# A change to a kernel

A Trainium2 kernel in raw Bass. Each change is traced through the code before it is run; then its result is given, and at the end why.

## The inputs

From the reference program:

~~~python
kernel_name = 'mk_cond_seq_d4_seqx_r4_b946c6'
~~~

The reference program's inputs, by name, type and shape:

~~~text
x: float32 [4, 512, 256]
cond_1024: float32 [4, 256]
L0_cond_norm1_w: float32 [256]
L0_cond_film1_w: float32 [256, 512]
L0_cond_film1_b: float32 [512]
L0_cond_q_w: float32 [256, 256]
L0_cond_q_b: float32 [256]
L0_cond_k_w: float32 [256, 256]
L0_cond_k_b: float32 [256]
L0_cond_v_w: float32 [256, 256]
L0_cond_v_b: float32 [256]
L0_cond_proj_w: float32 [256, 256]
L0_cond_proj_b: float32 [256]
L0_cond_norm2_w: float32 [256]
L0_cond_film2_w: float32 [256, 512]
L0_cond_film2_b: float32 [512]
L0_cond_mlp_w1: float32 [256, 1024]
L0_cond_mlp_b1: float32 [1024]
L0_cond_mlp_w2: float32 [1024, 256]
L0_cond_mlp_b2: float32 [256]
L1_cond_mat_qkv_w: float32 [768, 256]
L1_cond_q_bias: float32 [256]
L1_cond_v_bias: float32 [256]
L1_cond_scale_mul: float32 [1, 16, 1, 1]
L1_cond_proj_w: float32 [256, 256]
L1_cond_proj_b: float32 [256]
L1_cond_ada_w: float32 [1536, 256]
L1_cond_ada_b: float32 [1536]
L1_cond_fc1_w: float32 [1024, 256]
L1_cond_fc1_b: float32 [1024]
L1_cond_fc2_w: float32 [256, 1024]
L1_cond_fc2_b: float32 [256]
L2_cond_Wqkv: float32 [256, 768]
L2_cond_bqkv: float32 [768]
L2_cond_Wproj: float32 [256, 256]
L2_cond_bproj: float32 [256]
L2_cond_W1: float32 [256, 1024]
L2_cond_b1: float32 [1024]
L2_cond_W2: float32 [1024, 256]
L2_cond_b2: float32 [256]
L2_cond_Wt: float32 [256, 1536]
L2_cond_bt: float32 [1536]
L2_cond_g1: float32 [256]
L2_cond_be1: float32 [256]
L2_cond_g2: float32 [256]
L2_cond_be2: float32 [256]
L3_cond_ln_g: float32 [256]
L3_cond_ln_b: float32 [256]
L3_cond_Wg: float32 [256, 256]
L3_cond_bg: float32 [256]
L3_cond_Wb: float32 [256, 256]
L3_cond_bb: float32 [256]
L3_cond_Wqkv: float32 [768, 256]
L3_cond_bqkv: float32 [768]
L3_cond_Wp: float32 [256, 256]
L3_cond_bp: float32 [256]
L3_cond_W1: float32 [1024, 256]
L3_cond_b1: float32 [1024]
L3_cond_W2: float32 [256, 1024]
L3_cond_b2: float32 [256]
~~~

## The kernel

This version passes the check below. Parts that the changes do not touch are left out, as marked.

~~~python
from contextlib import ExitStack
import concourse.bass as bass
from concourse import mybir
F32 = mybir.dt.float32
F32R = mybir.dt.float32r
ALU = mybir.AluOpType
ACT = mybir.ActivationFunctionType
AX_X = mybir.AxisListType.X
LAYERS, BATCH, TOK, DIM, HID = 4, 4, 512, 256, 1024
HEADS, HD = 16, 16
P = 128
CH = DIM // P
TT = TOK // P
MT = HID // P
UNITS = HEADS // 4
JOBS = LAYERS * BATCH
TICKS = UNITS * TT
LEAD = 6
SHIFT_BACK = 4
RING = 7
PROBS = 12
BLK = 64
KS = BLK - 1
EPS = (1e-6, 1e-6, 1e-5, 1e-5)
SCALE = (DIM ** -0.5, 1.0, HD ** -0.5, 1.0)
C_Q, C_K, C_V, C_B1, C_MB, C_G, C_BE, N_COL = 0, 2, 4, 6, 14, 22, 26, 30
R_PB, R_FB, R_LB, POST_ROWS = 0, DIM, 2 * DIM, 3 * DIM
GATE_ROWS = 2 * DIM
LAYER_ROWS = POST_ROWS + GATE_ROWS
R_QK, R_SM, HEAD_ROWS = 0, 2 * DIM, 2 * DIM + HEADS
def layer(j):
    return j // BATCH
def batch(j):
    return j % BATCH
def multi(j):
    return layer(j) > 0
def bounded(j):
    return layer(j) == 1
def paired(kind, u):
    return layer(u // UNITS) == (1 if kind == "scores" else LAYERS - 1)
def direct(j):
    return layer(j) in (0, LAYERS - 1)
CODE = {"s": "scores", "m": "max", "a": "av", "t": "shift", "g": "gmax", "u": "shift1", "K": "stack", "C":
# ... lines 44 to 60 left out
    if kind in ("load_mod", "modrow", "mod"):
        return [(l, i) for l in layers for i in range(mod_rows(l))]
    if kind in ("load_w1", "load_qkv"):
# ... lines 64 to 69 left out
    if kind in ("scores0", "soft0", "pT0"):
        return [(j, t) for j in range(BATCH) for t in range(TT)]
    if kind in ("qktok", "qkss", "qknorm"):
        return [(j, t) for j in many[:BATCH] for t in range(TT)]
    if kind in ("qkroot", "qkrs", "gmax", "shift1"):
        return [(j, i) for j in many[:BATCH] for i in range({"gmax": 16, "shift1": 2}.get(kind, 1))]
    if kind in ("final", "store", "gatefix"):
# ... lines 77 to 81 left out
def mod_rows(l):
    return 2 if l < LAYERS - 1 else 1
TURNS = (
# ... lines 85 to 124 left out
def plan_steps():
    turn = {kind: iter(sequence(kind)) for kind in CODE.values()}
    plan = []
    for token in " ".join(TURNS).split():
        code = token.rstrip("0123456789")
        for _ in range(int(token[len(code):] or 1)):
            plan.append((CODE[code], *next(turn[CODE[code]])))
    return plan
PLAN = plan_steps()
RINGED = ("hT1", "v", "qktok", "q", "k", "max", "shift", "gmax", "shift1", "oT1", "oT2", "proj", "hT2", "fc1",
          "fc2a", "fc2", "gate", "modrow", "mod", "pT0", "fold", "scores", "scores0")
NTH, USE, USES = {}, {}, []
# ... lines 137 to 151 left out
PIECES = [s for s in PLAN if s[0].startswith("split")]
EARLY = [("split_qkv", 0, i) for i in range(3)] + [("split_wp", 0, 0)] + [("hT1", 0, i) for i in range(CH)]
WARM, WARM_Q = 12, 5
# ... lines 155 to 174 left out
def nth(kind, a, i=0):
    return NTH[(kind, a, i)]
def use(kind, a, i=0):
    return USE[(kind, a, i)] + 1
def cond_blocks_kernel(nc, x, cond, cols, rows, wqkv, wp, w1, w2, wmod, wgate, out):
    x_v = x.rearrange("b (t p) d -> p b t d", p=P)
    out_v = out.rearrange("b (t p) d -> p b t d", p=P)
    with ExitStack() as ctx:
        def sb(name, shape, dt=F32):
            return ctx.enter_context(nc.sbuf_tensor(name, shape, dt))
        def over(name, shape):
            return nc.alloc_sbuf_tensor_at(name, shape, F32, offset=nc.sbuf_base - 4 * shape[1] * shape[2])
        def rounded(name, shape, back):
            return nc.alloc_sbuf_tensor_at(name, shape, F32R, offset=nc.sbuf_base - back)
        def sem(name):
            return ctx.enter_context(nc.semaphore(name))
        X = sb("X", [P, BATCH * TT, DIM])
        unit = sb("unit", [P, P], F32R)
        ident = unit[:, :].bitcast(F32)
        colv = sb("colv", [P, LAYERS, N_COL])
        rowp = sb("rowp", [P, POST_ROWS])
        rowg = sb("rowg", [BATCH, GATE_ROWS])
        rowh = sb("rowh", [P, HEAD_ROWS])
        condT = sb("condT", [P, CH, BATCH])
        condS = sb("condS", [P, CH, BATCH])
        smrow = rowh[:, R_SM:R_SM + HEADS]
        raised = colv[0:64, 1, C_Q:C_Q + 1]
        of_head = colv[:, LAYERS - 1, C_B1:C_B1 + 4]
        wqkv_h = sb("wqkv_h", [P, CH, 3 * DIM], F32R)
        wqkv_l = sb("wqkv_l", [P, CH, 3 * DIM], F32R)
        wp_h = sb("wp_h", [P, CH, DIM], F32R)
        wp_l = sb("wp_l", [P, CH, DIM], F32R)
        w1_h = sb("w1_h", [P, CH, HID], F32R)
        w1_l = sb("w1_l", [P, CH, HID], F32R)
        w2_h = sb("w2_h", [P, MT, DIM], F32R)
        w2_l = sb("w2_l", [P, MT, DIM], F32R)
        wmod_s = sb("wmod_s", [P, CH, 2 * DIM])
        modr = sb("modr", [P, 4, BATCH])
        mods = sb("mods", [P, 2, 4, BATCH])
        modb = sb("modb", [P, 2, 4, BATCH])
        raw = sb("raw", [P, CH, DIM])
        gates = sb("gates", [P, 2, 2 * DIM])
        folded_l0 = rounded("folded_l0", [P, TT, DIM], 4 * TT * DIM)
        kbar = sb("kbar", [P, CH, TOK], F32R)
        tok1 = over("tok1", [P, TT, DIM])
        tok2 = sb("tok2", [P, TT, DIM])
        hT_h = sb("hT_h", [P, CH, TOK], F32R)
        hT_l = sb("hT_l", [P, CH, TOK], F32R)
        hT_f = over("hT_f", [P, CH, TOK])
        postT_h = sb("postT_h", [P, CH, TOK], F32R)
        postT_l = sb("postT_l", [P, CH, TOK], F32R)
        postT_f = over("postT_f", [P, CH, TOK])
        sq = sb("sq", [P, TOK])
        mrow = sq[0:BATCH, :]
        condE = sq[:, 0:CH * BATCH].rearrange("p (c b) -> p c b", c=CH)
        qh = sb("qh", [P, 2, TOK], F32R)
        ql = sb("ql", [P, 2, TOK], F32R)
        kh = sb("kh", [P, 2, TOK], F32R)
        kl = sb("kl", [P, 2, TOK], F32R)
        SQ = [sb(f"SQ{i}", [P, 2, TOK], F32R) for i in range(4)]
        SK = [sb(f"SK{i}", [P, 2, TOK], F32R) for i in range(4)]
        VW = HEADS * (HD + 1)
        V, folded_h = [], []
        for i in range(2):
            V.append(sb(f"V{i}", [P, TT, VW + 16]))
            folded_h.append(rounded(f"folded_h{i}", [P, TT, VW + 16], 4 * TT * (VW + 16)))
# ... lines 241 to 261 left out
        def folded_v(b):
            return folded_h[b % 2][:, :, 0:DIM], (folded_l1 if b % 2 else folded_l0)[:, :, :]
        nm0, nb0, sum0, rc0 = [small[:, n, :] for small in [sb("small", [P, 4, TT])] for n in range(4)]
        grow = nc.dram_tensor("gate_rows", (LAYERS - 1, BATCH, GATE_ROWS), F32, kind="Internal").ap()
        AVB = ctx.enter_context(nc.psum_tensor("AVB", [P, TOK], F32))
        rings = ctx.enter_context(nc.psum_tensor("rings", [P, RING * TOK], F32))
        ring = [rings[:, TOK * i:TOK * i + TOK] for i in range(RING)]
        def double(kind, a, i):
            first = USE[(kind, a, i - i % 2)]
            return paired(kind, a) and USE[(kind, a, i - i % 2 + 1)] == first + 1 and first % RING < RING - 1
        def two_banks(kind, a, i):
            first = USE[(kind, a, i)] % RING
            return rings[:, TOK * first:TOK * first + 2 * TOK].rearrange("p (n k) -> p n k", n=2)
        def bank(kind, a, i=0):
            return ring[USE[(kind, a, i)] % RING]
# ... lines 277 to 294 left out
        cond_in, cols_in, rows_in = sem("cond_in"), sem("cols_in"), sem("rows_in")
        raw_in, in_w2 = sem("raw_in"), sem("in_w2")
        in_mod = [sem(f"in_mod{i}") for i in range(2)]
        in_gate, in_rowp, in_rowg = sem("in_gate"), sem("in_rowp"), sem("in_rowg")
# ... lines 299 to 301 left out
        warm_ready = sem("warm_ready")
        cond_ready = sem("cond_ready")
        vb_ready = sem("vb_ready")
        e_ready = sem("e_ready")
# ... lines 306 to 308 left out
        gates_ready = sem("gates_ready")
        grow_out = sem("grow_out")
        gate_in = [sem(f"gate_in{i}") for i in range(2)]
        final_dve = sem("final_dve")
# ... lines 313 to 315 left out
        def STACK_IN(u):
            return 16 * 6 * ((u - UNITS * BATCH) // 4 + 1)
        def GATE_IN(j):
            return 16 * ((j - BATCH) // 2 + 1)
        def SHIFT_IN(u):
            return 16 * 2 * ((u - UNITS * BATCH) // 4 + 1)
        def slot_free(eng, u):
            if u - 4 >= UNITS * BATCH:
                eng.wait_ge(pe_ring, use("scores", u - 4, 4 * TT - 1))
        def unit_job(u):
            return u // UNITS
        def wcond(l):
            return condS if l in (1, 2) else condT
        parts_of = {"split_qkv": (wqkv_h, wqkv_l), "split_wp": (wp_h, wp_l), "split_w1": (w1_h, w1_l)}
        def part(which, kind, i):
            w = w2_h if kind == "split_w2" else parts_of[kind][0]
            if which:
                w = w2_l if kind == "split_w2" else parts_of[kind][1]
            return w[:, 2 * i:2 * i + 2, :] if kind == "split_w2" else w[:, :, DIM * i:DIM * (i + 1)]
        def piece(kind, a, i):
            n = PIECES.index((kind, a, i))
            if n < len(first_in):
                where = gT_f[:, n, :] if n < MT // 2 else probs[:, n, :]
                return where.rearrange("p (c n) -> p c n", c=CH)
            return raw[:, :, :]
        block = ctx.enter_context(nc.Block())
        @block.sync
        def _(sp):
            sp.dma_start(X[:, 0:TT, :], x_v[:, 0]).then_inc(x_in[0], 16)
            sp.dma_start(wmod_s[:, :, :], wmod[0, :, 0:2 * DIM].rearrange("(c p) n -> p c n", p=P)).then_inc(in_mod[0], 16)
            sp.dma_start(condT[:, :, :], cond.rearrange("(c p) b -> p c b", p=P)).then_inc(cond_in, 16)
            sp.dma_start(colv[:, :, :], cols).then_inc(cols_in, 16)
            for kind, a, i in PLAN:
                if (kind, a, i) == ("load_mod", 0, 0):
                    continue
                if kind in ("load_qkv", "load_wp", "load_w1", "load_w2"):
                    step = ("split" + kind[4:], a, i)
                    n = PIECES.index(step)
                    if n > len(first_in):
                        sp.wait_ge(done[PIECES[n - 1][0]], nth(*PIECES[n - 1]))
                    if kind == "load_w2":
                        src = w2[a, DIM * i:DIM * (i + 1), :]
                    else:
                        src = {"load_qkv": wqkv, "load_wp": wp, "load_w1": w1}[kind][a, :, DIM * i:DIM * (i + 1)]
                    got = raw_in if n >= len(first_in) else first_in[n]
                    sp.dma_start(piece(*step), src.rearrange("(c p) n -> p c n", p=P)).then_inc(got, 16)
                    if (kind, a, i) == ("load_qkv", 0, 2):
                        sp.dma_start(X[:, TT:2 * TT, :], x_v[:, 1]).then_inc(x_in[1], 16)
                    if (kind, a, i) == ("load_w1", 0, 3):
                        for b in range(2, BATCH):
                            sp.dma_start(X[:, b * TT:(b + 1) * TT, :], x_v[:, b]).then_inc(x_in[b], 16)
                        sp.dma_start(rowh[:, :], rows[LAYERS * LAYER_ROWS:].partition_broadcast(P)).then_inc(rows_in, 16)
                elif kind == "load_rows":
                    if a > 0:
                        sp.wait_ge(y2, nth("fc2", a * BATCH - 1, 1))
                    r = a * LAYER_ROWS
                    sp.dma_start(rowp[:, :], rows[r:r + POST_ROWS].partition_broadcast(P)).then_inc(in_rowp, 16)
                elif kind == "load_mod":
                    if a > 0 and i == 0:
                        sp.wait_ge(pe_ring, use("modrow", a - 1, mod_rows(a - 1) - 1 if a > 1 else 0))
                    elif a > 0:
                        sp.wait_ge(pe_ring, use("modrow", a, 0))
                    if (a, i) == (2, 0):
                        sp.wait_ge(pe_ring, use("gate", 1))
                    elif a == 3:
                        sp.wait_ge(pe_ring, use("gate", 2))
                    dst = qk[:, 0:2, :] if (a, i) == (0, 1) else wmod_s
                    src = wmod[a, :, 2 * DIM * i:2 * DIM * (i + 1)]
                    sp.dma_start(dst[:, :, :], src.rearrange("(c p) n -> p c n", p=P)).then_inc(in_mod[i], 16)
                elif kind == "load_gate":
                    sp.wait_ge(pe_ring, use("modrow", a, mod_rows(a) - 1))
                    if a > 1:
                        sp.wait_ge(grow_out, 16 * (a - 1))
                    sp.dma_start(wmod_s[:, :, :], wgate[a - 1].rearrange("(c p) n -> p c n", p=P)).then_inc(in_gate, 16)
                    r = a * LAYER_ROWS + POST_ROWS
                    sp.dma_start(rowg[:, :], rows[r:r + GATE_ROWS].partition_broadcast(BATCH)).then_inc(in_rowg, 16)
                elif kind == "gateout":
                    sp.wait_ge(done["gate"], nth("gate", a))
                    sp.dma_start(grow[a - 1], rowg[:, :]).then_inc(grow_out, 16)
                elif kind == "gatecast":
                    sp.wait_ge(grow_out, 16 * layer(a))
                    if a - 2 >= BATCH and layer(a - 2) < LAYERS - 1:
                        sp.wait_ge(done["fc2"], nth("fc2", a - 2, 1))
                    elif a - 2 >= BATCH:
                        sp.wait_ge(done["final"], nth("final", a - 2, TT - 1))
                    if a - 2 < BATCH:
                        sp.wait_ge(pe_ring, use("proj", 2, 1))
                    sp.dma_start(gates[:, a % 2, :], grow[layer(a) - 1, batch(a)].partition_broadcast(P)
                                 ).then_inc(gate_in[a % 2], 16)
                elif kind == "stack":
                    j, g = divmod(a, UNITS)
                    sp.wait_ge(done["k"], nth("k", j, 1))
                    sp.wait_ge(done["q"], nth("q", j, 1))
                    slot_free(sp, a)
                    sp.wait_ge(const_ready, 1)
                    for stack, parts in ((SQ[a % 4], (qh, ql, qh)), (SK[a % 4], (kh, kh, kl))):
                        for r, part in enumerate(parts):
                            src = part[2 * HD * g:2 * HD * g + 2 * HD, :, :]
                            sp.dma_start(stack[r:P:4, :, :].bitcast(F32), src.bitcast(F32)).then_inc(stacked[a % 4], 16)
                elif kind == "crow":
                    sp.wait_ge(done["shift1"], nth("shift1", unit_job(a), 1))
# ... lines 417 to 421 left out
                elif kind == "shift" and i == 1:
                    sp.wait_ge(done["shift"], nth("shift", a, i))
                    for par in range(2):
# ... lines 425 to 427 left out
                        s = cT[r:r + 8, :]
                        src = bass.AP(s.tensor, s.offset, [[P, 8], [P, 1], [1, P]]).bitcast(F32)
                        sp.dma_start(dst, s.bitcast(F32)).then_inc(shifted[a % 4], 16)
                elif kind == "store":
# ... lines 432 to 438 left out
        def _(pe):
            def claim(kind, a, i):
                n = USE[(kind, a, i)]
                if n >= RING:
                    k, b, m = USES[n - RING]
                    if k == "proj" and not direct(b):
                        pe.wait_ge(y1, nth(k, b, m) - 2 * BATCH)
                    else:
                        freed = {"hT1": hi_in["hT1"], "hT2": hi_in["hT2"], "fc2": y2, "scores0": exp0}.get(k, done.get(k))
                        if k == "fold":
                            k, b, m = ("split_qkv", 0, 2) if m == 0 else ("split_wp", 0, 0)
                            freed = done[k]
                        pe.wait_ge(freed, nth(k, b, m))
                return ring[n % RING]
            def product(out, stationary, moving, first, last):
                (sh, sl), (mh, ml) = stationary, moving
                pe.matmul(out, sh, mh, start=first, stop=False)
                pe.matmul(out, sh, ml, start=False, stop=False)
                return pe.matmul(out, sl, mh, start=False, stop=last)
            pe.wait_ge(warm_ready, 1)
            for _ in range(WARM):
                pe.matmul(ring[RING - 1][:, :], SK[0][:, 0, 0:P], SK[0][:, 0, :], start=True, stop=True)
            pe.wait_ge(const_ready, 1)
            for kind, a, i in PLAN:
                o = claim(kind, a, i) if kind in RINGED else None
                mm = None
                if (kind, a, i) == ("q", 0, 0):
                    for _ in range(WARM_Q):
                        pe.matmul(o[:, :], SK[0][:, 0, 0:P], SK[0][:, 0, :], start=True, stop=True)
                if kind in ("q", "k", "qktok", "v"):
                    pe.wait_ge(done["hT1"], nth("hT1", a, 0))
                    part = {"q": 0, "k": 1, "qktok": 1, "v": 2}[kind]
                    pe.wait_ge(done["split_qkv"], nth("split_qkv", layer(a), part))
                if kind == "modrow":
                    pe.wait_ge(in_mod[i], 16 * (a + 1))
                    pe.wait_ge(cond_ready, 1)
                    src = qk[:, 0:2, :] if (a, i) == (0, 1) else wmod_s
                    for c in range(CH):
                        mm = pe.matmul(o[0:BATCH, :], wcond(a)[:, c, :], src[:, c, :],
                                       start=(c == 0), stop=(c == CH - 1))
                elif kind == "mod":
                    pe.wait_ge(done["modrow"], nth("modrow", a, i))
                    for m in range(4):
                        mm = pe.transpose(o[:, BATCH * m:BATCH * (m + 1)], mrow[:, m * P:(m + 1) * P],
                                          ident[0:BATCH, 0:BATCH])
                elif kind == "gate":
                    pe.wait_ge(in_gate, 16 * a)
                    pe.wait_ge(cond_ready, 1)
                    for c in range(CH):
                        mm = pe.matmul(o[0:BATCH, :], wcond(a)[:, c, :], wmod_s[:, c, :],
                                       start=(c == 0), stop=(c == CH - 1))
                elif kind in ("hT1", "hT2"):
                    src = tok1 if kind == "hT1" else tok2
                    norm = "norm1" if kind == "hT1" else "norm2"
                    pe.wait_ge(done[norm], nth(norm, a))
                    for t in range(TT):
                        mm = pe.transpose(o[:, t * P:(t + 1) * P], src[:, t, i * P:(i + 1) * P], ident[:, :])
                elif kind == "v":
                    for t in range(2):
                        for c in range(CH):
                            if t == 0:
                                pe.wait_ge(done["hT1"], nth("hT1", a, c))
                            tok = (2 * i + t) * P
                            mm = product(o[:, t * DIM:(t + 1) * DIM], [h[:, c, tok:tok + P] for h in (hT_h, hT_l)],
                                         [w[:, c, 2 * DIM:3 * DIM] for w in (wqkv_h, wqkv_l)], c == 0, c == CH - 1)
                elif kind == "qktok":
                    for c in range(CH):
                        pe.wait_ge(done["hT1"], nth("hT1", a, c))
                        mm = product(o[:, :], [h[:, c, i * P:(i + 1) * P] for h in (hT_h, hT_l)],
                                     [w[:, c, 0:2 * DIM] for w in (wqkv_h, wqkv_l)], c == 0, c == CH - 1)
                elif kind in ("q", "k"):
                    off = DIM * (kind == "k") + i * P
                    if layer(a) == 1:
                        pe.wait_ge(done["qknorm"], nth("qknorm", a, TT - 1))
                        for t in range(TT):
                            mm = pe.transpose(o[:, t * P:(t + 1) * P], qk[:, t, off:off + P], ident[:, :])
                    else:
                        for c in range(CH):
# ... lines 517 to 550 left out
                elif kind == "av":
# ... lines 552 to 557 left out
                    for n in range(4):
                        pe.wait_ge(done["scores"], 4 * t + n + 1)
                        h = 4 * g + n
                        mm = pe.matmul(AVB[32 * n:32 * n + 32, :], V[j % 2][:, i, (HD + 1) * h:(HD + 1) * h + 32],
                                       probs[:, (4 * t + n) % PROBS, :],
                                       start=(i == 0), stop=(i == TT - 1))
                    mm.then_inc(pe_av, 1)
                    continue
                elif kind == "scores0":
# ... lines 567 to 600 left out
                elif kind == "oT2":
                    if a == JOBS - 1:
                        for t in range(2):
                            pe.wait_ge(done["oT1"], nth("oT1", a, 2 * i + t))
                            for c in range(CH):
                                mm = pe.transpose(o[:, DIM * c + t * P:DIM * c + (t + 1) * P],
                                                  tok2[:, 2 * i + t, c * P:(c + 1) * P], ident[:, :])
                        mm.then_inc(pe_ring, 1)
                        continue
                    pe.wait_ge(done["oT1"], nth("oT1", a, TT - 1))
# ... lines 611 to 629 left out
                elif kind in ("fc2a", "fc2"):
                    h = int(kind == "fc2")
                    for t in range(2):
                        tok = (2 * i + t) * P
                        for m in range(MT // 2):
# ... lines 635 to 637 left out
                            mm = product(o[:, t * DIM:(t + 1) * DIM], [x[:, m, tok:tok + P] for x in (gT_h, gT_l)],
                                         [w[:, h * MT // 2 + m, :] for w in (w2_h, w2_l)], m == 0, m == MT // 2 - 1)
                if mm is not None:
                    mm.then_inc(pe_ring, 1)
        @block.scalar
        def _(act):
            act.wait_ge(cond_in, 16)
            act.activation(condE[:, :, :], condT[:, :, :], ACT.Exp, scale=-1.0).then_inc(e_ready, 1)
            act.wait_ge(cols_in, 16)
            for kind, a, i in PLAN:
                if kind.startswith("split") and (kind, a, i) not in EARLY:
# ... lines 649 to 651 left out
                    if a > 0:
                        last = {"split_qkv": [("q", a * BATCH - 1, 1), ("k", a * BATCH - 1, 1), ("v", a * BATCH - 1, 1)][i % 3]
                                if a != 2 or i == 2 else ("qktok", a * BATCH - 1, TT - 1), "split_wp": ("proj", a * BATCH - 1, 1),
                                "split_w1": ("fc1", a * BATCH - 1, 2 * i + 1),
                                "split_w2": ("fc2a" if i < 2 else "fc2", a * BATCH - 1, 1)}[kind]
                        act.wait_ge(pe_ring, use(*last))
                    act.activation(part(0, kind, i), piece(kind, a, i), ACT.Copy).then_inc(w_hi, 1)
                elif kind == "headscale":
                    act.wait_ge(clip_ready, 1)
                    act.activation(smrow[:, :], smrow[:, :], ACT.Exp)
                    act.activation(raised, raised, ACT.Exp).then_inc(done[kind], 1)
                elif kind == "modrow":
                    act.wait_ge(pe_ring, use(kind, a, i))
                    if i > 0 or a > 0:
                        act.wait_ge(pe_ring, use("mod", a, 0) if i > 0 else use("mod", a - 1, mod_rows(a - 1) - 1))
                    act.activation(mrow[:, :], bank(kind, a, i)[0:BATCH, :], ACT.Copy
                                   ).then_inc(done[kind], 1)
                elif kind in ("hT1", "hT2"):
                    l, b, second = layer(a), batch(a), kind == "hT2"
                    act.wait_ge(pe_ring, use(kind, a, i))
                    act.wait_ge(done["mod"], nth("mod", l, min(int(second), mod_rows(l) - 1)))
                    n = 2 * second + i
                    if not second and a > 0 and i == 0:
                        act.wait_ge(pe_ring, use("v", a - 1, 1))
                    if second and i == 0 and POST_READ[(kind, a, i)]:
                        act.wait_ge(pe_ring, use(*POST_READ[(kind, a, i)]))
                    hi = postT_h if second else hT_h
                    full = postT_f if second else hT_f
# ... lines 680 to 683 left out
                elif kind == "v":
                    act.wait_ge(pe_ring, use(kind, a, i))
                    if i == 0 and a >= 2:
                        if multi(a - 2):
                            act.wait_ge(pe_av, nth("av", UNITS * (a - 1) - 1, TT - 1))
                        else:
                            act.wait_ge(pe_ring, use("proj", a - 2, 1))
                    src = bank(kind, a, i)
                    if multi(a):
                        if layer(a) in (1, LAYERS - 1) and batch(a) < 2 and i == 0:
# ... lines 694 to 699 left out
                    else:
                        act.activation(folded_v(a)[0][:, 2 * i:2 * i + 2, :],
                                       src[:, :].rearrange("p (t d) -> p t d", t=2), ACT.Copy).then_inc(hi_v0, 1)
                elif kind == "qkss":
                    t = nth(kind, a, i) - 1
# ... lines 705 to 707 left out
                    if (a, i) == (2 * BATCH - 1, 0):
                        act.wait_ge(pe_ring, use("mod", 2, 0))
                    act.activation(sq[:, :], qk[:, i, :], ACT.Square).then_inc(sq_ready, 1)
                elif kind == "qkroot":
                    act.wait_ge(ss_ready, nth(kind, a))
                    act.activation(rs[:, :, :], ss[:, :, :], ACT.Sqrt).then_inc(done[kind], 1)
                elif kind in ("q", "k"):
# ... lines 715 to 723 left out
                    if l == 1:
                        act.activation(hi[:, i, :], bank(kind, a, i)[:, :], ACT.Copy).then_inc(hi_qk[kind], 1)
                    else:
                        act.activation(hi[:, i, :], bank(kind, a, i)[:, :], ACT.Identity,
# ... lines 728 to 751 left out
                elif kind == "pT0":
# ... lines 753 to 755 left out
                    act.activation(pT_h[:, :, i * P:(i + 1) * P],
                                   bank(kind, a, i)[:, :].rearrange("p (k q) -> p k q", k=TT),
                                   ACT.Copy).then_inc(hi_in[kind], 1)
                elif kind == "av" and i == TT - 1:
                    act.wait_ge(pe_av, nth("av", a, i))
# ... lines 761 to 763 left out
                    if g == 0 and j == BATCH:
                        act.wait_ge(pe_ring, use("proj", j - 1, 1))
                    act.activation(oU[:, g, :], AVB[:, :], ACT.Copy).then_inc(unit_out, 1)
                elif kind == "oT2":
                    l = layer(a)
# ... lines 769 to 799 left out
                        ins.then_inc(done["fc1"], 1)
        @block.vector
        def _(dve):
            n_seq = [0]
            def link(ins):
                n_seq[0] += 1
                ins.then_inc(dve_seq, 1)
                dve.wait_ge(dve_seq, n_seq[0])
            nc.vector.memset(SK[0][:, :, :].bitcast(F32), 1.0).then_inc(warm_ready, 1)
            for i in range(1, 4):
                nc.vector.memset(SK[i][:, :, :].bitcast(F32), 1.0)
            nc.vector.memset(m16[:, :].bitcast(F32), 0.0)
            link(nc.vector.memset(mhalf[:, :], -0.5))
            dve.wait_ge(e_ready, 1)
            link(nc.vector.tensor_scalar(condE[:, :, :], condE[:, :, :], 1.0, None, ALU.add))
            link(nc.vector.reciprocal(condE[:, :, :], condE[:, :, :]))
            nc.vector.tensor_tensor(condS[:, :, :], condT[:, :, :], condE[:, :, :], ALU.mult).then_inc(cond_ready, 1)
            dve.wait_ge(cols_in, 16)
            dve.wait_ge(const_ready, 1)
            for c in range(CH):
                ins = nc.vector.tensor_scalar(vb[:, c, :], ident[:, :], 0.0, colv[:, 0, C_V + c:C_V + c + 1], ALU.mult, ALU.add)
            ins.then_inc(vb_ready, 1)
            for kind, a, i in PLAN:
                if kind == "headscale":
                    dve.wait_ge(const_ready, 1)
                    eighths = rcp[:, 0, 0:8]
                    link(nc.vector.tensor_reduce(eighths, ident[:, :].rearrange("p (n d) -> p n d", d=HD), AX_X, ALU.add))
                    link(nc.vector.tensor_tensor(of_head, eighths[:, 0:4], eighths[:, 4:8], ALU.add))
                    link(nc.vector.tensor_scalar(of_head, of_head, 0.25, None, ALU.mult))
                    nc.vector.tensor_scalar(colv[:, LAYERS - 1, C_V:C_V + 2], colv[:, LAYERS - 1, C_V:C_V + 2],
                                            DIM ** -0.5, None, ALU.mult)
                    dve.wait_ge(rows_in, 16)
                    nc.vector.tensor_scalar(raised, raised, LOG100, LOG_RAISE, ALU.min, ALU.add)
                    nc.vector.tensor_scalar(smrow[:, :], rowh[:, R_SM:R_SM + HEADS], LOG100, None, ALU.min
                                            ).then_inc(clip_ready, 1)
                elif kind == "mod":
                    l, q, n = a, a % 2, 2 * i
                    dve.wait_ge(pe_ring, use(kind, a, i))
                    if l >= 2:
                        dve.wait_ge(done["hT2"], nth("hT2", (l - 1) * BATCH - 1, CH - 1))
                    if nth(kind, a, i) > 1:
                        dve.wait_ge(done["mod"], nth(kind, a, i) - 1)
                    mb = colv[:, l, C_MB + 4 * i:C_MB + 4 * i + 4].unsqueeze(2).to_broadcast([P, 4, BATCH])
                    link(nc.vector.tensor_tensor(modr[:, :, :], bank(kind, a, i)[:, 0:4 * BATCH].rearrange(
                        "p (m b) -> p m b", b=BATCH), mb, ALU.add))
                    sc, sh = modr[:, 0:2, :], modr[:, 2:4, :]
                    g = colv[:, l, C_G + n:C_G + n + 2].unsqueeze(2).to_broadcast([P, 2, BATCH])
                    be = colv[:, l, C_BE + n:C_BE + n + 2].unsqueeze(2).to_broadcast([P, 2, BATCH])
                    if l < LAYERS - 1:
                        link(nc.vector.tensor_scalar(sc, sc, 1.0, None, ALU.add))
                    link(nc.vector.tensor_tensor(mods[:, q, n:n + 2, :], sc, g, ALU.mult))
                    link(nc.vector.tensor_tensor(sc, sc, be, ALU.mult))
                    nc.vector.tensor_tensor(modb[:, q, n:n + 2, :], sc, sh, ALU.add).then_inc(done["mod"], 1)
                elif (kind, a, i) in EARLY and kind == "hT1":
                    dve.wait_ge(hi_in[kind], nth(kind, a, i))
                    nc.vector.tensor_tensor(hT_l[:, i, :], hT_f[:, i, :], hT_h[:, i, :].bitcast(F32), ALU.subtract
                                            ).then_inc(done[kind], 1)
                elif kind == "split_wp" and a == 0:
                    dve.wait_ge(pe_ring, use("fold", 0, 1))
                    dve.wait_ge(in_rowp, 16)
                    nc.vector.tensor_tensor(rowp[:, R_PB:R_PB + DIM], bank("fold", 0, 1)[:, 0:DIM], rowp[:, R_PB:R_PB + DIM],
                                            ALU.add).then_inc(done[kind], 1)
                elif (kind, a, i) == ("split_qkv", 0, 2):
                    dve.wait_ge(pe_ring, use("fold", 0, 0))
# ... lines 864 to 870 left out
                    nc.vector.tensor_tensor(part(1, kind, i), piece(kind, a, i), part(0, kind, i).bitcast(F32), ALU.subtract
                                            ).then_inc(done[kind], 1)
                elif kind == "vones":
                    if layer(a) == 1:
                        dve.wait_ge(pe_ring, use("proj", a - 2, 1))
                        nc.vector.memset(V[a % 2][:, :, :], 1.0).then_inc(done[kind], 1)
                    else:
                        dve.wait_ge(pe_av, nth("av", UNITS * (a - 1) - 1, TT - 1))
                        sums = V[a % 2][:, :, 0:VW].rearrange("p t (h e) -> p t h e", e=HD + 1)[:, :, :, HD:HD + 1]
                        nc.vector.memset(sums, DIM ** 0.5).then_inc(done[kind], 1)
                elif kind == "gate":
                    dve.wait_ge(pe_ring, use(kind, a))
                    dve.wait_ge(in_rowg, 16 * a)
                    nc.vector.tensor_tensor(rowg[:, :], bank(kind, a)[0:BATCH, :], rowg[:, :], ALU.add
                                            ).then_inc(done["gate"], 1)
                elif kind in ("stat1", "stat2") and not (kind == "stat2" and a == JOBS - 1):
                    w = int(kind == "stat2")
                    l, b = layer(a), batch(a)
                    if w:
                        dve.wait_ge(done["proj"], nth("proj", a, 1))
                    elif l == 0:
                        dve.wait_ge(x_in[b], 16)
                    else:
                        dve.wait_ge(done["fc2"], nth("fc2", a - BATCH, 1))
                    if nth(kind, a) > 1:
                        dve.wait_ge(rstd2 if w else rstd1, nth(kind, a) - 1)
# ... lines 897 to 903 left out
                    if l == 0:
                        link(ins)
                        link(nc.vector.tensor_tensor(var[:, w, :], mv[:, w, :, 0], mv[:, w, :, 0], ALU.mult))
                        ins = nc.vector.tensor_tensor(var[:, w, :], var[:, w, :], mv[:, w, :, 1], ALU.add)
                    ins.then_inc(done[kind], 1)
                elif kind == "oT2":
# ... lines 910 to 951 left out
                elif kind == "final" and a == JOBS - 1:
# ... lines 953 to 957 left out
                    nc.vector.scalar_tensor_tensor(out=tok2[:, i, :], in0=tok2[:, i, :], scalar=rstd[:, 1, i:i + 1],
                                                   in1=tmp[:, i, :], op0=ALU.mult, op1=ALU.add).then_inc(final_dve, 1)
                elif kind == "qktok":
                    dve.wait_ge(pe_ring, use(kind, a, i))
# ... lines 962 to 965 left out
                    nc.vector.tensor_tensor(qk[:, i, :], bank(kind, a, i)[:, :], rowh[:, R_QK:R_QK + TOK],
                                            ALU.add).then_inc(done[kind], 1)
                elif kind == "qkss":
                    t = nth(kind, a, i) - 1
# ... lines 970 to 972 left out
                    nc.vector.tensor_reduce(ss[:, i, :], sq[:, :].rearrange("p (h d) -> p h d", d=HD),
                                            AX_X, ALU.add).then_inc(done[kind], 1)
                elif kind == "qkroot":
                    dve.wait_ge(done["qkss"], nth("qkss", a, TT - 1))
# ... lines 977 to 984 left out
                elif kind == "qknorm":
                    dve.wait_ge(done["qkrs"], nth("qkrs", a))
                    r = rs[:, i, :].unsqueeze(2).to_broadcast([P, 2 * HEADS, HD])
                    v = qk[:, i, :].rearrange("p (h d) -> p h d", d=HD)
                    nc.vector.tensor_tensor(v, v, r, ALU.mult).then_inc(done[kind], 1)
                elif kind in ("q", "k"):
                    l = layer(a)
# ... lines 992 to 994 left out
                    if l == 1:
                        nc.vector.tensor_tensor(lo[:, i, :], bank(kind, a, i)[:, :], hi[:, i, :].bitcast(F32),
                                                ALU.subtract).then_inc(done[kind] if kind == "q" else k_lo, 1)
                        if kind == "k":
# ... lines 999 to 1004 left out
                            nc.vector.tensor_tensor(kbar[:, i, :].rearrange("p (n k) -> p n k", n=4),
                                                    total.unsqueeze(1).to_broadcast([P, 4, P]),
                                                    of_head.unsqueeze(2).to_broadcast([P, 4, P]), ALU.mult).then_inc(kbar_ready, 1)
                    else:
                        nc.vector.scalar_tensor_tensor(out=lo[:, i, :], in0=bank(kind, a, i)[:, :],
                                                       scalar=colv[:, l, col:col + 1], in1=hi[:, i, :].bitcast(F32),
                                                       op0=ALU.add, op1=ALU.subtract).then_inc(done[kind], 1)
                elif kind == "gmax":
                    half, chunk, c = i % 2, i // 2 % 2, i // 4
# ... lines 1014 to 1068 left out
                elif kind == "soft0":
                    dve.wait_ge(exp0, nth(kind, a, i))
                    link(nc.vector.reciprocal(rc0[:, i:i + 1], sum0[:, i:i + 1]))
                    nc.vector.tensor_scalar(probs[:, i, :], probs[:, i, :], rc0[:, i:i + 1], None,
                                            ALU.mult).then_inc(done["soft0"], 1)
                elif kind == "oT1":
                    dve.wait_ge(pe_ring, use(kind, a, i))
# ... lines 1076 to 1107 left out
                elif kind in ("proj", "fc2a", "fc2"):
# ... lines 1109 to 1116 left out
                    if kind == "fc2":
                        dve.wait_ge(done["fc2a"], nth("fc2a", a, i))
                        nc.vector.tensor_tensor(dst, src, dst, ALU.add).then_inc(y2, 1)
                    else:
                        nc.vector.tensor_tensor(dst, src, rowp[:, off:off + DIM].unsqueeze(1).to_broadcast([P, 2, DIM]),
                                                ALU.add).then_inc(y1 if kind == "proj" else done["fc2a"], 1)
        @block.gpsimd
        def _(pool):
            n_seq = [0]
            def link(ins):
                n_seq[0] += 1
                ins.then_inc(pool_seq, 1)
                pool.wait_ge(pool_seq, n_seq[0])
# ... lines 1130 to 1135 left out
            for kind, a, i in PLAN:
# ... lines 1137 to 1169 left out
                elif kind == "fc2" or kind == "proj" and not direct(a):
# ... lines 1171 to 1182 left out
                    else:
                        pool.wait_ge(done["norm2"], nth("norm2", a))
                    nc.gpsimd.tensor_tensor(xs, xs, y, ALU.add).then_inc(done[kind], 1)
                elif kind == "gatefix":
                    pool.wait_ge(gate_in[a % 2], GATE_IN(a))
# ... lines 1188 to 1193 left out
                    nc.gpsimd.tensor_tensor(gm, gm, rowp[:, R_FB:R_FB + DIM], ALU.mult)
                    nc.gpsimd.tensor_tensor(bt, bt, sq[:, 0:DIM], ALU.add).then_inc(gates_ready, 1)
                elif kind == "bias":
                    pool.wait_ge(done["norm1"], nth("norm1", a))
# ... lines 1198 to 1212 left out
                elif kind == "final" and a < JOBS - 1:
# ... lines 1214 to 1218 left out
                    link(nc.gpsimd.tensor_tensor(t, t, gates[:, a % 2, DIM:2 * DIM], ALU.add))
                    nc.gpsimd.tensor_tensor(t, t, X[:, TT * b + i, :], ALU.add).then_inc(done["final"], 1)
LOG100 = 4.605170185988092
LOG_RAISE = -0.328504066972036
def kernel(**inputs):
# ... lines 1224 to 1228 left out
    def regroup(w):
        return w.reshape(HEADS, HD, 3, -1).transpose(2, 0, 1, 3).reshape(3 * DIM, -1)
    def parts(w, order):
        return np.concatenate([w[..., DIM * n:DIM * (n + 1)] for n in order], axis=-1)
    def by_unit(w, blocks):
        out = [w[..., DIM * n:DIM * (n + 1)] for n in range(w.shape[-1] // DIM)]
        for n in range(blocks):
            v = out[n].reshape(-1, UNITS, 2, 2, HD).transpose(0, 2, 1, 3, 4)
            out[n] = v.reshape(w.shape[:-1] + (DIM,))
        return np.concatenate(out, axis=-1)
# ... lines 1239 to 1256 left out
    bqkv = [np.concatenate([g["L0_cond_q_b"], g["L0_cond_k_b"], g["L0_cond_v_b"]]),
            np.concatenate([np.tile(np.repeat(g["L1_cond_scale_mul"].reshape(UNITS, 2, 2).transpose(0, 2, 1), TT), 4),
# ... lines 1259 to 1269 left out
    rows = np.concatenate([v for l in range(LAYERS) for v in (pb[l], fb[l], lb[l], gb[l])] + [
        by_unit(g["L1_cond_q_bias"], 1), zero,
        g["L1_cond_scale_mul"].reshape(UNITS, 2, 2).transpose(1, 0, 2).reshape(-1)])
# ... lines 1273 to 1276 left out
    for name, a in host.items():
        a = np.ascontiguousarray(a)
        arrays[f"in_{name}"] = a
        args.append(nc.dram_tensor(f"in_{name}", a.shape, mybir.dt.from_np(a.dtype), kind="ExternalInput").ap())
    out = nc.dram_tensor("out", (BATCH, TOK, DIM), F32, kind="ExternalOutput").ap()
# ... lines 1282 to 1285 left out
~~~

## The check

Each version is built for the chip and then run in the instruction-level simulator with its race detector on. The run must end, and the outputs must be finite and agree with the reference within bounds. A version can fail by a data race, a semaphore race, a deadlock, NaN or inf, wrong values, a read of memory that it has not written, or a refusal by the build. The simulator fills memory that was never written with NaN and refuses most reads of bytes that still belong to an earlier tile.

## Change 1, to the kernel above

~~~diff
--- before.py
+++ after.py
@@ -193,10 +193,10 @@
         ident = unit[:, :].bitcast(F32)
         colv = sb("colv", [P, LAYERS, N_COL])
         rowp = sb("rowp", [P, POST_ROWS])
-        rowg = sb("rowg", [BATCH, GATE_ROWS])
+        rowg = sb("rowg", [P, P])
         rowh = sb("rowh", [P, HEAD_ROWS])
         condT = sb("condT", [P, CH, BATCH])
-        condS = sb("condS", [P, CH, BATCH])
+        condP = sb("condP", [P, 2, CH, 32])
         smrow = rowh[:, R_SM:R_SM + HEADS]
         raised = colv[0:64, 1, C_Q:C_Q + 1]
         of_head = colv[:, LAYERS - 1, C_B1:C_B1 + 4]
@@ -225,7 +225,7 @@
         postT_l = sb("postT_l", [P, CH, TOK], F32R)
         postT_f = over("postT_f", [P, CH, TOK])
         sq = sb("sq", [P, TOK])
-        mrow = sq[0:BATCH, :]
+        mrow = sq[:, 0:P]
         condE = sq[:, 0:CH * BATCH].rearrange("p (c b) -> p c b", c=CH)
         qh = sb("qh", [P, 2, TOK], F32R)
         ql = sb("ql", [P, 2, TOK], F32R)
@@ -325,7 +325,7 @@
         def unit_job(u):
             return u // UNITS
         def wcond(l):
-            return condS if l in (1, 2) else condT
+            return condP[:, int(l in (1, 2))]
         parts_of = {"split_qkv": (wqkv_h, wqkv_l), "split_wp": (wp_h, wp_l), "split_w1": (w1_h, w1_l)}
         def part(which, kind, i):
             w = w2_h if kind == "split_w2" else parts_of[kind][0]
@@ -341,9 +341,9 @@
         block = ctx.enter_context(nc.Block())
         @block.sync
         def _(sp):
+            sp.dma_start(condT[:, :, :], cond.rearrange("(c p) b -> p c b", p=P)).then_inc(cond_in, 16)
             sp.dma_start(X[:, 0:TT, :], x_v[:, 0]).then_inc(x_in[0], 16)
             sp.dma_start(wmod_s[:, :, :], wmod[0, :, 0:2 * DIM].rearrange("(c p) n -> p c n", p=P)).then_inc(in_mod[0], 16)
-            sp.dma_start(condT[:, :, :], cond.rearrange("(c p) b -> p c b", p=P)).then_inc(cond_in, 16)
             sp.dma_start(colv[:, :, :], cols).then_inc(cols_in, 16)
             for kind, a, i in PLAN:
                 if (kind, a, i) == ("load_mod", 0, 0):
@@ -385,15 +385,18 @@
                 elif kind == "load_gate":
                     sp.wait_ge(pe_ring, use("modrow", a, mod_rows(a) - 1))
                     if a > 1:
-                        sp.wait_ge(grow_out, 16 * (a - 1))
+                        sp.wait_ge(grow_out, 16 * 4 * (a - 1))
                     sp.dma_start(wmod_s[:, :, :], wgate[a - 1].rearrange("(c p) n -> p c n", p=P)).then_inc(in_gate, 16)
                     r = a * LAYER_ROWS + POST_ROWS
-                    sp.dma_start(rowg[:, :], rows[r:r + GATE_ROWS].partition_broadcast(BATCH)).then_inc(in_rowg, 16)
+                    for n in range(4):
+                        sp.dma_start(rowg[32 * n:32 * n + BATCH, :], rows[r + P * n:r + P * (n + 1)].partition_broadcast(BATCH)
+                                     ).then_inc(in_rowg, 16)
                 elif kind == "gateout":
                     sp.wait_ge(done["gate"], nth("gate", a))
-                    sp.dma_start(grow[a - 1], rowg[:, :]).then_inc(grow_out, 16)
+                    for n in range(4):
+                        sp.dma_start(grow[a - 1, :, P * n:P * (n + 1)], rowg[32 * n:32 * n + BATCH, :]).then_inc(grow_out, 16)
                 elif kind == "gatecast":
-                    sp.wait_ge(grow_out, 16 * layer(a))
+                    sp.wait_ge(grow_out, 16 * 4 * layer(a))
                     if a - 2 >= BATCH and layer(a - 2) < LAYERS - 1:
                         sp.wait_ge(done["fc2"], nth("fc2", a - 2, 1))
                     elif a - 2 >= BATCH:
@@ -450,6 +453,12 @@
                             freed = done[k]
                         pe.wait_ge(freed, nth(k, b, m))
                 return ring[n % RING]
+            def row_by_quarters(out, stationary, moving):
+                for c in range(CH):
+                    for n in range(4):
+                        ins = pe.matmul(out[32 * n:32 * n + 32, 0:P], stationary[:, c, :], moving[:, c, n * P:(n + 1) * P],
+                                        start=(c == 0), stop=(c == CH - 1))
+                return ins
             def product(out, stationary, moving, first, last):
                 (sh, sl), (mh, ml) = stationary, moving
                 pe.matmul(out, sh, mh, start=first, stop=False)
@@ -473,20 +482,14 @@
                     pe.wait_ge(in_mod[i], 16 * (a + 1))
                     pe.wait_ge(cond_ready, 1)
                     src = qk[:, 0:2, :] if (a, i) == (0, 1) else wmod_s
-                    for c in range(CH):
-                        mm = pe.matmul(o[0:BATCH, :], wcond(a)[:, c, :], src[:, c, :],
-                                       start=(c == 0), stop=(c == CH - 1))
+                    mm = row_by_quarters(o, wcond(a), src)
                 elif kind == "mod":
                     pe.wait_ge(done["modrow"], nth("modrow", a, i))
-                    for m in range(4):
-                        mm = pe.transpose(o[:, BATCH * m:BATCH * (m + 1)], mrow[:, m * P:(m + 1) * P],
-                                          ident[0:BATCH, 0:BATCH])
+                    mm = pe.transpose(o[:, 0:P], mrow[:, :], ident[:, :])
                 elif kind == "gate":
                     pe.wait_ge(in_gate, 16 * a)
                     pe.wait_ge(cond_ready, 1)
-                    for c in range(CH):
-                        mm = pe.matmul(o[0:BATCH, :], wcond(a)[:, c, :], wmod_s[:, c, :],
-                                       start=(c == 0), stop=(c == CH - 1))
+                    mm = row_by_quarters(o, wcond(a), wmod_s)
                 elif kind in ("hT1", "hT2"):
                     src = tok1 if kind == "hT1" else tok2
                     norm = "norm1" if kind == "hT1" else "norm2"
@@ -664,7 +667,7 @@
                     act.wait_ge(pe_ring, use(kind, a, i))
                     if i > 0 or a > 0:
                         act.wait_ge(pe_ring, use("mod", a, 0) if i > 0 else use("mod", a - 1, mod_rows(a - 1) - 1))
-                    act.activation(mrow[:, :], bank(kind, a, i)[0:BATCH, :], ACT.Copy
+                    act.activation(mrow[:, :], bank(kind, a, i)[:, 0:P], ACT.Copy
                                    ).then_inc(done[kind], 1)
                 elif kind in ("hT1", "hT2"):
                     l, b, second = layer(a), batch(a), kind == "hT2"
@@ -809,11 +812,14 @@
             for i in range(1, 4):
                 nc.vector.memset(SK[i][:, :, :].bitcast(F32), 1.0)
             nc.vector.memset(m16[:, :].bitcast(F32), 0.0)
+            nc.vector.memset(condP[:, :, :, :], 0.0)
+            nc.vector.memset(rowg[:, :], 0.0)
             link(nc.vector.memset(mhalf[:, :], -0.5))
             dve.wait_ge(e_ready, 1)
             link(nc.vector.tensor_scalar(condE[:, :, :], condE[:, :, :], 1.0, None, ALU.add))
             link(nc.vector.reciprocal(condE[:, :, :], condE[:, :, :]))
-            nc.vector.tensor_tensor(condS[:, :, :], condT[:, :, :], condE[:, :, :], ALU.mult).then_inc(cond_ready, 1)
+            nc.vector.tensor_copy(condP[:, 0, :, 0:BATCH], condT[:, :, :])
+            nc.vector.tensor_tensor(condP[:, 1, :, 0:BATCH], condT[:, :, :], condE[:, :, :], ALU.mult).then_inc(cond_ready, 1)
             dve.wait_ge(cols_in, 16)
             dve.wait_ge(const_ready, 1)
             for c in range(CH):
@@ -840,8 +846,8 @@
                     if nth(kind, a, i) > 1:
                         dve.wait_ge(done["mod"], nth(kind, a, i) - 1)
                     mb = colv[:, l, C_MB + 4 * i:C_MB + 4 * i + 4].unsqueeze(2).to_broadcast([P, 4, BATCH])
-                    link(nc.vector.tensor_tensor(modr[:, :, :], bank(kind, a, i)[:, 0:4 * BATCH].rearrange(
-                        "p (m b) -> p m b", b=BATCH), mb, ALU.add))
+                    link(nc.vector.tensor_tensor(modr[:, :, :], bank(kind, a, i)[:, 0:P].rearrange(
+                        "p (m x) -> p m x", x=32)[:, :, 0:BATCH], mb, ALU.add))
                     sc, sh = modr[:, 0:2, :], modr[:, 2:4, :]
                     g = colv[:, l, C_G + n:C_G + n + 2].unsqueeze(2).to_broadcast([P, 2, BATCH])
                     be = colv[:, l, C_BE + n:C_BE + n + 2].unsqueeze(2).to_broadcast([P, 2, BATCH])
@@ -880,8 +886,8 @@
                         nc.vector.memset(sums, DIM ** 0.5).then_inc(done[kind], 1)
                 elif kind == "gate":
                     dve.wait_ge(pe_ring, use(kind, a))
-                    dve.wait_ge(in_rowg, 16 * a)
-                    nc.vector.tensor_tensor(rowg[:, :], bank(kind, a)[0:BATCH, :], rowg[:, :], ALU.add
+                    dve.wait_ge(in_rowg, 16 * 4 * a)
+                    nc.vector.tensor_tensor(rowg[:, :], bank(kind, a)[:, 0:P], rowg[:, :], ALU.add
                                             ).then_inc(done["gate"], 1)
                 elif kind in ("stat1", "stat2") and not (kind == "stat2" and a == JOBS - 1):
                     w = int(kind == "stat2")
~~~

### Trace

1. The hunks in order.
- `rowg` goes from [4, 512] to [128, 128]. `condS` is replaced by `condP` [128, 2, 2, 32].
- `mrow` goes from `sq[0:4, :]` to `sq[:, 0:128]`.
- `wcond` now returns a slice of `condP`.
- SP: the `condT` load moves to the front of the queue.
- SP: the rowg load and the `grow` store each become four DMAs. The waits on `grow_out` become 64·(a-1) and 64·layer.
- PE: the helper `row_by_quarters` serves modrow and gate, and mod becomes one 128x128 transpose.
- ACT: the modrow copy reads `[:, 0:P]`.
- DVE: two memsets, one tensor_copy into condP, a new output for the SiLU product, new views in mod and gate, and a wait of 64·a on `in_rowg`.

2. Space, per partition. rowg took 2048 bytes and now takes 512. condS took 32 and condP takes 2·2·32·4 = 512. The net is 1056 bytes less. `over` and `rounded` place tensors relative to `nc.sbuf_base` after the changed allocations, so their aliases move together with their hosts. There is no growth.

3. Who writes condP before PE reads it? `memset(condP[:, :, :, :], 0.0)` comes first. Then come the rowg memset and the linked mhalf memset, whose wait on `dve_seq` is passed before anything later. Vector is a strict FIFO, so the condP memset is finished by then. Two more linked operations on condE follow. After them `tensor_copy(condP[:, 0, :, 0:BATCH], condT)` and the product into `condP[:, 1, ...]` write disjoint halves, and neither reads the other's output. `cond_ready` sits on the later one, in the same FIFO; the vb loop uses the same form, with one increment on its last instruction. PE waits `cond_ready` in both modrow and gate. condT has landed, since DVE waited `e_ready` and ACT had waited `cond_in` at 16. Columns 4..31 hold zeros, so nothing unwritten is read.

4. Does wcond choose the same data? For l = 1, 2 the index is 1, which is condT·1/(1+exp(-condT)), the old condS. For l = 0, 3 it is 0, the plain copy. The slice has shape [128, 2, 32], and `stationary[:, c, :]` is [128, 32]. It indexes a 4-D tensor with two indices, as `x_v[:, 0]` does on an access pattern. Nothing printed suggests that the tensor form rejects this.

5. The quarter matmuls. For c=0, n=0 the output is partitions 0..31, columns 0..127, with moving columns 0..127. For n=1 it is partitions 32..63 with moving 128..255. For n=3 it is 96..127 with moving 384..511. Then c=1 runs over the same four with start false and stop true. Could a `start` at n=1 clear the bits of n=0? The Trainium skill (PSUM page) puts the zero region at the bank times the quadrants written. With M=32 each start clears only its own quadrant, so the c=1 pass accumulates in all four. The starts at 0/32/64/96 are legal column tiles, and column tiles may write different partitions of one bank together. The printed av loop has the same structure on AVB. Matmuls complete in program order, so the increment on (c=1, n=3) covers all eight.

6. Is everything ACT reads from the bank written? `bank(...)[:, 0:P]` covers 128 partitions and 128 columns. The four quarters write 32 rows each, so the cover is complete. Rows 32n+4..32n+31 are sums of zeros times loaded weights, hence 0. The weights have landed: `in_mod[i]` is waited on at 16·(a+1), and `in_gate` at 16·a.

7. Layout through mod. mrow[32n+b, p] holds row b, column 128n+p. The transpose puts that at o[p, 32n+b]. DVE views 128 columns as (4, 32) and takes `[:, :, 0:BATCH]`, giving [p, m, b] = row b, column 128m+p. The old code gave o[p, 4m+b] from mrow[b, 128m+p], the same value. The shape is [P, 4, 4] against mb [P, 4, 4]. The identity is `ident[:, :]`, full size, already used by hT1 and behind `const_ready`. The fp32 transpose writes fp32 to PSUM, which is legal.

8. Does the wider partition span of mrow introduce a race in `sq`? Old bytes were partitions 0..3, columns 0..511; new are all partitions, columns 0..127. The other printed users are condE `sq[:, 0:8]`, the squares `sq[:, :]`, the reduce over `sq[:, :]`, and gatefix `sq[:, 0:DIM]`. Each already overlapped the old mrow on partitions 0..3, so each pair already needed an order. The change removes none of those waits. For condE: its last reader is the instruction that increments cond_ready, PE waits on that before modrow(0,0), and ACT waits `pe_ring` before writing mrow. For mrow reuse, ACT waits `use("mod", a, 0)` or that of a-1, and the one transpose carries that increment. That holds.

9. Does the wider use of ring banks collide? modrow and gate now touch four quadrants instead of one. `claim` waits on the consumer of the bank's earlier use, and previous kinds such as hT1 or v are consumed by instructions spanning all partitions. On release, the modrow bank is freed by ACT's done, the gate bank by DVE's done["gate"], and the mod bank by done["mod"]. In mod the only PSUM reader is the first linked instruction, and the increment comes on the last. Part of the scores, max and shift code is left out, and so is part of the plan, but the claim rule itself is printed.

10. rowg contents and counts. The memset precedes `cond_ready`, on the same FIFO. The first load into rowg follows an SP wait on `pe_ring` for modrow(1, 1), which follows cond_ready, so the DMA cannot overtake the memset. For a=1, four loads bring `in_rowg` to 64 and DVE waits for 64, the full total. DVE then adds over 128x128; rows never loaded are 0 plus 0. Four gateouts bring `grow_out` to 64. Load_gate(2) waits for 64 = 16·4·1 before overwriting rowg, so the stores have read it. Then in_rowg reaches 128, and for a=3 the waits are grow_out 128 and in_rowg 192. Can a later batch's increments meet a wait early? No: batch 2 of either semaphore is issued only after grow_out 64, which itself needs done["gate"] for layer 1. Gatecast waits 64, 128 or 192, again full totals. Four DMAs sharing a semaphore are harmless where only the whole sum is waited on.

11. DMA indices. `rows[r+128n : r+128(n+1)]` broadcast to 4 matches rowg[32n:32n+4, 0:128]. The store goes to grow[a-1, :, 128n:128n+128], shape [4, 128]. The four cover 512 columns, so `gates[:, a % 2, :]` gets the same row as before. PE writes column 128n+p at partition 32n+b, column p, and rowg has the same layout. The sum is right.

12. The moved condT load has its own semaphore, and nothing depends on its place in the queue. No cycle arises. The new waits never exceed the increments: 4·16 per layer.

13. Weighing. No race, short count, unwritten read or layout error turned up. The riskiest new access is ACT and DVE reading all 128 partitions of a bank filled by quadrant-wise accumulation. It is closed by `start=(c == 0)` on 32-row outputs and by condP's zero fill. What remains is hidden use of rowg or sq in lines left out. The forecast is that the version passes.

Verdict before the run: it passes the check (chance of passing: 89 in 100).

### Result

The version passed the check.

## Why change 1 passed

A near version read memory that it had not written, or went out of bounds:

~~~text
RuntimeError: Attempt to read data for psum tensor rings (id: 2) accessed memory that's partially uninitialized
~~~

From that version to this one:

~~~diff
--- before.py
+++ after.py
@@ -197,5 +197,5 @@
         rowh = sb("rowh", [P, HEAD_ROWS])
         condT = sb("condT", [P, CH, BATCH])
-        condS = sb("condS", [P, CH, BATCH])
+        condP = sb("condP", [P, 2, CH, 32])
         smrow = rowh[:, R_SM:R_SM + HEADS]
         raised = colv[0:64, 1, C_Q:C_Q + 1]
@@ -326,5 +326,5 @@
             return u // UNITS
         def wcond(l):
-            return condS if l in (1, 2) else condT
+            return condP[:, int(l in (1, 2))]
         parts_of = {"split_qkv": (wqkv_h, wqkv_l), "split_wp": (wp_h, wp_l), "split_w1": (w1_h, w1_l)}
         def part(which, kind, i):
@@ -457,5 +457,5 @@
                 for c in range(CH):
                     for n in range(4):
-                        ins = pe.matmul(out[32 * n:32 * n + BATCH, 0:P], stationary[:, c, :], moving[:, c, n * P:(n + 1) * P],
+                        ins = pe.matmul(out[32 * n:32 * n + 32, 0:P], stationary[:, c, :], moving[:, c, n * P:(n + 1) * P],
                                         start=(c == 0), stop=(c == CH - 1))
                 return ins
@@ -813,9 +813,12 @@
                 nc.vector.memset(SK[i][:, :, :].bitcast(F32), 1.0)
             nc.vector.memset(m16[:, :].bitcast(F32), 0.0)
+            nc.vector.memset(condP[:, :, :, :], 0.0)
+            nc.vector.memset(rowg[:, :], 0.0)
             link(nc.vector.memset(mhalf[:, :], -0.5))
             dve.wait_ge(e_ready, 1)
             link(nc.vector.tensor_scalar(condE[:, :, :], condE[:, :, :], 1.0, None, ALU.add))
             link(nc.vector.reciprocal(condE[:, :, :], condE[:, :, :]))
-            nc.vector.tensor_tensor(condS[:, :, :], condT[:, :, :], condE[:, :, :], ALU.mult).then_inc(cond_ready, 1)
+            nc.vector.tensor_copy(condP[:, 0, :, 0:BATCH], condT[:, :, :])
+            nc.vector.tensor_tensor(condP[:, 1, :, 0:BATCH], condT[:, :, :], condE[:, :, :], ALU.mult).then_inc(cond_ready, 1)
             dve.wait_ge(cols_in, 16)
             dve.wait_ge(const_ready, 1)
~~~

The place most likely to break is the full-height read of a bank that a product of only 4 condition rows fills. ACT reads `bank(kind, a, i)[:, 0:P]` in modrow and DVE reads `bank(kind, a)[:, 0:P]` in gate, so rows 32n+4 to 32n+31 of each quadrant must be written.

`out[32 * n:32 * n + 32, 0:P]` with n = 0 to 3 writes all 128 partitions. It needs a 32-column stationary operand, which `condP` [P, 2, CH, 32] and `wcond` supply. The memset of `condP` to 0.0 makes columns 4 to 31 defined, so the spare rows are zeros.

The near version wrote `out[32 * n:32 * n + BATCH, 0:P]`, 4 rows per quadrant, or 16 of 128. Its message names `rings` as "partially uninitialized". The message does not name the reader; it is likely the ACT copy for the first modrow, since gate is used only from layer 1. It also lacked the memset of `rowg`, whose unloaded rows the gate add reads.

The deciding rule, no read of unwritten memory, comes from the check and the message. That each `start` clears only its own bank and quadrant comes from the Trainium skill's PSUM page, and it lets the c = 1 pass accumulate in all four quadrants.

On a chip. No chip run of this version is shown, and a pass in the simulator leaves that open.

The trace in hindsight. The forecast was right. Step 6 decided it: four quarters of 32 rows cover the 128 partitions that ACT reads. Steps 3 and 10 add the zero fill of `condP` and of `rowg`. The recounts hold: 2080 bytes become 1024, 1056 less; the totals are 64, 128 and 192. Step 9 rests partly on left-out consumers and on the plan's order, and step 8 covers only the printed users of `sq`; step 13 admits such hidden uses. The pass settles these doubts for the simulator's run only, along with step 4's question whether `condP[:, int(l in (1, 2))]` is accepted.

To carry over. When a narrow matmul result is spread over PSUM quadrants and then read at full height, check that the matmul's own output rows, not just its useful ones, cover every partition read, and that the padding columns of its stationary operand are filled first.
